# Moving the first MLP block's first two token tiles from PE transposes to the DRAM-and-VectorE transpose path

A Trainium2 kernel in raw Bass, reviewed for correctness before it was run.

## The reference

~~~python
import numpy as np
import jax
import jax.numpy as jnp
def _softmax(x, axis=-1):
    return jax.nn.softmax(x, axis=axis)
def _gelu(x):
    return jax.nn.gelu(x, approximate=True)
def _silu(x):
    return jax.nn.silu(x)
def _sigmoid(x):
    return jax.nn.sigmoid(x)
def _layernorm(x, axis=-1, eps=1e-05):
    m = jnp.mean(x, axis=axis, keepdims=True)
    v = jnp.var(x, axis=axis, keepdims=True)
    return (x - m) / jnp.sqrt(v + eps)
def _scatter_add(tgt, idx, src, axis=0):
    return tgt.at[idx].add(src)
def _segment_sum(src, seg, n):
    return jax.ops.segment_sum(src, seg, n)
kernel_name = 'mk_flamingo_gated_d1_seqx_r4_55e778'
def setup_inputs(seed: int=0):
    np.random.seed(seed)
    _w = jnp.asarray
    def _rec_inputs():
        import jax
        import jax.numpy as jnp
        _rk = jax.random.key(seed)
        x = -0.000125 + 0.9999 * jax.random.normal(jax.random.fold_in(_rk, 1), (4, 512, 512), jnp.float32)
        _lenS = 512 - jax.random.randint(jax.random.fold_in(_rk, 7), (4,), 0, max(1, 512 // 4) + 1, jnp.int32)
        _lenS2 = 512 - jax.random.randint(jax.random.fold_in(_rk, 8), (4,), 0, max(1, 512 // 4) + 1, jnp.int32)
        itok_BxS_13_99985 = jax.random.randint(jax.random.fold_in(_rk, 11), (4, 512), 13, 99986, jnp.int32)
        _ctx_2048P = jax.random.normal(jax.random.fold_in(_rk, 12), (4, 16, 512), jnp.float32)
        _ctx_2048c = jax.random.dirichlet(jax.random.fold_in(_rk, 512), 0.3 * jnp.ones((16,), jnp.float32), (4, 512))
        _ctx_2048t = jnp.einsum('bsk,bkd->bsd', _ctx_2048c, _ctx_2048P)
        _ctx_2048t = _ctx_2048t * jax.lax.rsqrt(jnp.mean(jnp.square(_ctx_2048t)) + 1e-12) * 0.953939
        ctx_2048 = 6.82029e-06 + 0.0200006 * (_ctx_2048t + 0.3 * jax.random.normal(jax.random.fold_in(_rk, 612), (4, 512, 512), jnp.float32))
        _g = jax.random.normal(jax.random.fold_in(_rk, 9001), (2, 1), jnp.float32)
        _g = jnp.sign(_g) * jnp.maximum(jnp.abs(_g), 1.0) + (_g == 0) * 1.0
        g_xattn = _g[0]
        g_ffn = _g[1]
        return (x, itok_BxS_13_99985, ctx_2048, g_xattn, g_ffn)
    x, itok_BxS_13_99985, ctx_2048, g_xattn, g_ffn = _rec_inputs()
    def _L0_xattn_setup():
        import jax, jax.numpy as jnp
        import numpy as np
        B, S, D = (4, 1024, 512)
        E = 4
        F = 2048 // E
        VOCAB = 25000
        key = jax.random.key(seed)
        k1, k2, k3, k4, k5 = jax.random.split(key, 5)
        hidden_states = jax.random.normal(k1, (B, S, D), dtype=jnp.float32)
        token_ids = jax.random.randint(k2, (B, S), 0, VOCAB, dtype=jnp.int64)
        Wg = jax.random.normal(k3, (E, F, D), dtype=jnp.float32) * 0.02
        Wu = jax.random.normal(k4, (E, F, D), dtype=jnp.float32) * 0.02
        Wd = jax.random.normal(k5, (E, D, F), dtype=jnp.float32) * 0.02
        return {'hidden_states': hidden_states, 'token_ids': token_ids, 'Wg': Wg, 'Wu': Wu, 'Wd': Wd}
    _L0_xattn_all = _L0_xattn_setup()
    _L0_xattn_in = {k: v for k, v in _L0_xattn_all.items() if k in ()}
    del _L0_xattn_all
    def _L0_ffn_setup():
        import jax, jax.numpy as jnp
        import numpy as np
        HIDDEN = 512
        INTER = 1408
        B, S = (2, 512)
        def _ternary(key, shape):
            return jax.random.randint(key, shape, -1, 2).astype(jnp.float32)
        key = jax.random.key(seed)
        ks = jax.random.split(key, 7)
        x = jax.random.normal(ks[0], (B, S, HIDDEN), dtype=jnp.float32)
        gate_w = _ternary(ks[1], (INTER, HIDDEN))
        up_w = _ternary(ks[2], (INTER, HIDDEN))
        down_w = _ternary(ks[3], (HIDDEN, INTER))
        gate_s = jax.random.uniform(ks[4], (INTER,), minval=0.01, maxval=0.1, dtype=jnp.float32)
        up_s = jax.random.uniform(ks[5], (INTER,), minval=0.01, maxval=0.1, dtype=jnp.float32)
        down_s = jax.random.uniform(ks[6], (HIDDEN,), minval=0.01, maxval=0.1, dtype=jnp.float32)
        return {'x': x, 'gate_w': gate_w, 'up_w': up_w, 'down_w': down_w, 'gate_s': gate_s, 'up_s': up_s, 'down_s': down_s}
    _L0_ffn_all = _L0_ffn_setup()
    _L0_ffn_in = {k: v for k, v in _L0_ffn_all.items() if k in ('gate_w', 'up_w', 'down_w', 'gate_s', 'up_s', 'down_s')}
    del _L0_ffn_all
    return {'x': x, 'itok_BxS_13_99985': itok_BxS_13_99985, 'ctx_2048': ctx_2048, 'g_xattn': g_xattn, 'g_ffn': g_ffn, 'L0_ffn_gate_w': _L0_ffn_in['gate_w'], 'L0_ffn_up_w': _L0_ffn_in['up_w'], 'L0_ffn_down_w': _L0_ffn_in['down_w'], 'L0_ffn_gate_s': _L0_ffn_in['gate_s'], 'L0_ffn_up_s': _L0_ffn_in['up_s'], 'L0_ffn_down_s': _L0_ffn_in['down_s']}
def reference(x, itok_BxS_13_99985, ctx_2048, g_xattn, g_ffn, L0_ffn_gate_w, L0_ffn_up_w, L0_ffn_down_w, L0_ffn_gate_s, L0_ffn_up_s, L0_ffn_down_s):
    import jax
    import jax.numpy as jnp
    def _L0_xattn_ref(hidden_states, token_ids, Wg, Wu, Wd):
        import jax, jax.numpy as jnp
        import numpy as np
        B, S, D = (4, 1024, 512)
        E = 4
        F = 2048 // E
        VOCAB = 25000
        tokens_per_expert = VOCAB // E
        tid = jnp.clip(token_ids, 0, VOCAB - 1)
        expert_ids = jnp.minimum(tid // tokens_per_expert, E - 1)
        out = jnp.zeros_like(hidden_states)
        for e in range(E):
            g = jax.nn.silu(jnp.einsum('bsd,fd->bsf', hidden_states, Wg[e]))
            u = jnp.einsum('bsd,fd->bsf', hidden_states, Wu[e])
            y = jnp.einsum('bsf,df->bsd', g * u, Wd[e])
            out = jnp.where((expert_ids == e)[..., None], y, out)
        return out
    def _L0_ffn_ref(x, gate_w, up_w, down_w, gate_s, up_s, down_s):
        import jax, jax.numpy as jnp
        import numpy as np
        HIDDEN = 512
        INTER = 1408
        B, S = (2, 512)
        def _ternary(key, shape):
            return jax.random.randint(key, shape, -1, 2).astype(jnp.float32)
        b, s, h = x.shape
        xf = x.reshape(b * s, h)
        g = jnp.einsum('th,ih->ti', xf, gate_w) * gate_s
        u = jnp.einsum('th,ih->ti', xf, up_w) * up_s
        hdn = jax.nn.silu(g) * u
        out = jnp.einsum('ti,hi->th', hdn, down_w) * down_s
        return out.reshape(b, s, -1)
    x = x + jnp.tanh(g_xattn[0]) * _L0_xattn_ref(_layernorm(x, axis=-1), itok_BxS_13_99985, ctx_2048, ctx_2048, ctx_2048)
    x = x + jnp.tanh(g_ffn[0]) * _L0_ffn_ref(_layernorm(x, axis=-1), L0_ffn_gate_w, L0_ffn_up_w, L0_ffn_down_w, L0_ffn_gate_s, L0_ffn_up_s, L0_ffn_down_s)
    return x
_drawn_inputs = setup_inputs
def setup_inputs(seed=0):
    import zlib
    import numpy as np
    out = dict(_drawn_inputs(seed))
    spreads = {}
    factors = {}
    for name, (base, spread) in spreads.items():
        noise = np.random.default_rng([zlib.crc32(name.encode()), seed]).standard_normal(out[name].shape)
        drawn = base * np.exp(spread * noise) if base else spread * noise
        out[name] = jnp.asarray(drawn.astype(out[name].dtype))
    for name, factor in factors.items():
        out[name] = (out[name] * factor).astype(out[name].dtype)
    return out
~~~

## The kernel before

This version passed the check below.

Parts that the change does not touch are left out, as marked.

~~~python
from contextlib import ExitStack
import concourse.bass as bass
from concourse import mybir
from concourse.bass import ds
F32 = mybir.dt.float32
F32R = mybir.dt.float32r
FP16 = mybir.dt.float16
I32 = mybir.dt.int32
U32 = mybir.dt.uint32
U16 = mybir.dt.uint16
ALU = mybir.AluOpType
ACT = mybir.ActivationFunctionType
AX = mybir.AxisListType.X
P = 128
TOKENS = 2048
D = 512
KC = D // P
EXPERTS = 4
VOCAB = 25000
PER_EXPERT = VOCAB // EXPERTS
TILES = TOKENS // P
STEPS = TILES + EXPERTS - 1
CT = TOKENS // P
INTER = 1408
IC = INTER // P
BLOCK = 4
BLOCKS = TILES // BLOCK
PIECE = INTER // 2
PIECES = 2 * KC * 2
RING = 8
NEAR = 6
ROWS = NEAR + BLOCK
WIDE = D + 16
ROUND = 1.5 * 2 ** 30
CHECKS = PIECES + IC
STATS_AT = 10
PIECES_AT = 2
NORM_AT = 14
WEIGHTS_BEHIND = {2: 4, 3: 5, 7: 6, 9: 7}
PACKED = 15
EPS = 1e-5
PASSES = [(0, 0), (1, 0), (0, 1)]
CTX_WORDS = EXPERTS * KC * 2 * D
XBUF_WORDS = BLOCK * 2 * D
PREP_AT = {5: 0, 6: 1, 7: 2, 8: 3}
TURN_AT = {c + 2: t for c, t in PREP_AT.items()}
ON_PE = 7
AHEAD = STEPS - ON_PE
TURNED = AHEAD + TILES - BLOCK
QUADS = 4
ON_POOL = [(1, 2), (1, 3), (2, 0), (2, 1), (2, 2), (3, 0), (3, 1)]
ON_VECTOR = [(e, c) for e in range(EXPERTS) for c in range(KC) if (e, c) not in ON_POOL]
HALF = D // 2
def ring_slot(k):
    return (k + 2) % RING
def row_slot(b, t):
    return t + NEAR * ((b + 1) % 2)
def down_slot(c):
    return 2 + (c + 3) % 4
def build(nc, x, ids, ctxT, g_x, g_f, guT, dwT, gate_s, up_s, down_s, out):
    scratch = nc.dram_tensor("x1_rows", [2 * TOKENS + STEPS * P, WIDE], F32).ap()
    ctx_v = ctxT.rearrange("e (c p) f -> e p c f", p=P)
    turned = nc.dram_tensor("turned_rows", [TURNED, QUADS, P, P], F32).ap()
# ... lines 64 to 66 left out
    with ExitStack() as ctx:
        def sb(name, shape, dt):
            return ctx.enter_context(nc.sbuf_tensor(name, shape, dt))
        def psum(name):
            return ctx.enter_context(nc.psum_tensor(name, [P, D], F32))
        def sem(name):
            return ctx.enter_context(nc.semaphore(name))
# ... lines 74 to 98 left out
        sidx = sb("sidx", [P, STEPS], U32)
        tiles = sb("tiles", [1, 2, STEPS], I32)
        packed = sb("packed", [1, 2], I32)
        inow = sb("inow", [P, 1], U32)
        hp = [nc.alloc_sbuf_tensor_at(f"hp{n}", [P, 2, D], F32R, offset=at) for n, at in enumerate(
            (parts_base, parts_base + 2 * D * 4, work_base + IC * 2 * D * 4))]
        spare = work_base + (CTX_WORDS + XBUF_WORDS // 2) * 4
        down_junk = nc.alloc_sbuf_tensor_at("down_junk", [P, D], FP16, offset=work_base + (CTX_WORDS + 6 * D + WIDE) * 4)
        checked = nc.alloc_sbuf_tensor_at("checked", [P, 2, D], F32, offset=spare)
        xq0 = nc.alloc_sbuf_tensor_at("xq0", [P, D], F32, offset=work_base + (CTX_WORDS + 2 * D) * 4)
        xt0 = nc.alloc_sbuf_tensor_at("xt0", [P, D], F32, offset=work_base + (CTX_WORDS + 3 * D) * 4)
        far = nc.alloc_sbuf_tensor_at("far", [P, RING - NEAR, 6 * D], F32, offset=work_base + CTX_WORDS * 4)
        wraw = nc.alloc_sbuf_tensor_at("wraw", [P, 2 * KC, 2, INTER], F32, offset=wgu_base)
        wgu_bytes = 2 * KC * 2 * INTER * 4
        ctx_in_bytes = EXPERTS * KC * D * 4
        ctx_in = nc.alloc_sbuf_tensor_at("ctx_in", [P, EXPERTS, KC, D], F32,
                                         offset=wgu_base + wgu_bytes - ctx_in_bytes)
        route_at = [wgu_base + 3 * 2 * INTER * 4]
        def rt(name, shape, dt):
            count = 1
            for n in shape[1:]:
                count *= n
            at = route_at[0]
            route_at[0] = (at + count * (2 if dt == FP16 else 4) + 31) // 32 * 32
            assert route_at[0] <= wgu_base + wgu_bytes - ctx_in_bytes
            return nc.alloc_sbuf_tensor_at(name, shape, dt, offset=at)
        ids_i = rt("ids_i", [P, CT], I32)
        bound = rt("bound", [P, EXPERTS - 1, CT], I32)
# ... lines 127 to 178 left out
        def up_ps(i):
            return (bank[1], bank[7])[i]
        def xbuf(b):
            base = CTX_WORDS - XBUF_WORDS * (b % 2)
            return work[:, ds(base, XBUF_WORDS)]
        def xpart(b, u, s):
            base = CTX_WORDS - XBUF_WORDS * (b % 2)
            return work[:, ds(base + (2 * u + s) * D, D)]
        def tile_x(s):
            return parts[:, s, :]
        def tile_h(s):
            return parts[:, 2 + s, :]
        def every_fourth(a, c):
            return a[:, :].rearrange("p (q c) -> p c q", c=KC)[:, c, :]
        def quarter_rows(expert=False):
            return xq0[:, :] if expert else rows[:, NEAR - 2, 0:D]
        def turned_x(expert=False):
            return xt0[:, :] if expert else rows[:, NEAR - 1, 0:D]
        def ctx_w(e, c, s):
            return work[:, ds(e * (KC * 2 * D) + (c * 2 + s) * D, D)]
        def down_w(c, s):
            return work[:, (c * 2 + s) * D:(c * 2 + s + 1) * D]
        names = """ids_in small_in consts route_pe route_sb route_step tables_ready low_ready first_ready
            row_landed w_hi w_lo down_hi down_lo rows_a rows_b
            bn_parts bn_mv var_ready rstd_ready xn_ready xt_done xhi_ready xlo_ready
            bn0_parts bn0_mv var0_ready rstd0_ready xn0_ready xt0_done xhi0_ready xlo0_ready
            z_done y_done silu_ready h_ready ht_done early_index early_row xn_out xq_in xt_ready hhi_ready hlo_ready u_done rows_ready
            scaled gates_ready dsb_ready ctx_hi ctx_lo out_stored  held
            check_landed sums_done checks_done loose_step loose_ready loose_counted flag_ready
            acc_done table_loaded first_half xt_half xhi_half pads token_in pool_ctx_lo""".split()
        S = {n: sem(n) for n in names}
        slot_landed = [sem(f"slot_landed{n}") for n in range(RING)]
        ctx_landed = [sem(f"ctx_landed{e}") for e in range(EXPERTS)]
        down_landed = [sem(f"down_landed{n}") for n in range(4)]
        stored = [sem(f"stored{n}") for n in range(2)]
        last_stored = [sem(f"last_stored{t}") for t in range(BLOCK)]
        def tile_stored(k):
            return stored[k % 2], 16 * (k // 2 + 1)
        def hold(eng):
            eng.sem_inc(S["held"])
        block = ctx.enter_context(nc.Block(no_gpsimd_drain=True))
        @block.sync
        def _(sp):
# ... lines 222 to 227 left out
            for s, src in enumerate((gate_s, up_s)):
                sp.dma_start(gs[:, s, :], src).then_inc(S["small_in"], 16)
            sp.wait_ge(S["table_loaded"], 1)
            for s, src in enumerate((g_x, g_f)):
                sp.dma_start(gg[:, s:s + 1], src.partition_broadcast(P)).then_inc(S["small_in"], 16)
# ... lines 233 to 254 left out
            def load_half(b, half_):
                t = BLOCK * b + 2 * half_
                at = row_slot(b, 2 * half_)
                if b == 0:
                    for k in range(t + EXPERTS - 1, t + EXPERTS + 1):
                        sp.wait_ge(*tile_stored(k))
                sp.dma_start(rows[:, at:at + 2, :], x1_v[:, t:t + 2, :])\
                  .then_inc((S["rows_a"], S["rows_b"])[half_], 16)
# ... lines 263 to 267 left out
            def turn_rows(n):
                sp.wait_ge(S["xn_ready"], n + ON_PE + 1)
                sp.dma_start(turned[n].rearrange("i p c -> p i c"),
                             (tmp if n < AHEAD else xn)[:, :].rearrange("p (i c) -> p i c", i=QUADS))\
                  .then_inc(S["xn_out"], 16)
                if n < AHEAD:
                    loads_between(n)
                sp.wait_ge(S["xn_out"], 16 * (n + 1))
                if n:
                    sp.wait_ge(S["xt_ready"], n)
                sp.dma_start(quarter_rows(n < AHEAD),
                             turned[n].rearrange("i (a g) c -> (i a) (g c)", g=QUADS)).then_inc(S["xq_in"], 16)
            for n in range(AHEAD):
                turn_rows(n)
                if n == 3:
                    sp.wait_ge(S["ctx_lo"], len(ON_VECTOR))
                    sp.wait_ge(S["pool_ctx_lo"], len(ON_POOL))
                if n in WEIGHTS_BEHIND:
                    weight_row(WEIGHTS_BEHIND[n])
            for c in range(IC):
                if c < 4:
                    sp.wait_ge(*tile_stored((11, 16, 17, 18)[c]))
                else:
                    sp.wait_ge(S["down_lo"], c - 3)
                sp.dma_start(rows[:, down_slot(c), 0:D], dw_v[c]).then_inc(down_landed[c % 4], 16)
            sp.wait_ge(S["down_lo"], IC)
            for b in range(1, BLOCKS):
                if b > 1:
                    sp.wait_ge(S["out_stored"], 16 * BLOCK * (b - 1))
                load_half(b, 0)
                load_half(b, 1)
                for t in range(BLOCK):
                    turn_rows(AHEAD + BLOCK * (b - 1) + t)
            sp.wait_ge(S["out_stored"], 16 * BLOCK * (BLOCKS - 1))
            for t in range(BLOCK):
                sp.wait_ge(last_stored[t], 16)
        @block.gpsimd
        def _(pool):
            exact = dict(allow_small_or_imprecise_dtypes=True)
            pool.memset(half[:, :], -0.5).then_inc(S["consts"], 1)
            pool.iota(bound[:, :, :], pattern=[[PER_EXPERT, EXPERTS - 1], [0, CT]], base=PER_EXPERT,
# ... lines 309 to 338 left out
            def store(k):
                pool.indirect_dma_start(
                    scratch, bass.IndirectOffsetOnAxis(ap=sidx[:, k:k + 1], axis=0),
                    ring_rows(k)[:, 0, :], None).then_inc(stored[k % 2], 16)
            def ctx_lo(n_from, n_to):
                for n in range(n_from, n_to):
                    e, c = ON_POOL[n]
                    pool.wait_ge(S["ctx_hi"], KC * e + c + 1)
                    pool.tensor_tensor(ctx_w(e, c, 1), ctx_in[:, e, c, :], ctx_w(e, c, 0).bitcast(F32),
                                       ALU.subtract).then_inc(S["pool_ctx_lo"], 1)
            def token_in(k, count=1):
                pool.tensor_copy(ring_rows(k, count)[:, :, D:D + 1].bitcast(U32),
                                 gidx[:, k:k + count].unsqueeze(2))\
                    .then_inc(S["token_in"], count)
            def inverse_std(m):
                pool.wait_ge(S["var_ready"], m + 1)
# ... lines 355 to 362 left out
            pool.indirect_dma_start(
                far[0:16, ring_slot(5) - NEAR, 0:D], None, x,
                bass.IndirectOffsetOnAxis(ap=inow[0:16, 0:1], axis=0)).then_inc(S["early_row"], 16)
            pool.memset(rows[:, 0:NEAR, D:WIDE], 0.0).then_inc(S["pads"], 1)
            pool.memset(far[:, :, D:WIDE], 0.0).then_inc(S["pads"], 1)
            pool.wait_ge(S["first_ready"], 1)
            gather(0)
# ... lines 370 to 373 left out
            gather(3)
            pool.wait_ge(S["pads"], 2)
            token_in(0, 4)
            token_in(4, 2)
# ... lines 378 to 386 left out
            gather(5)
            pool.wait_ge(S["token_in"], 6)
            pool.wait_ge(S["tables_ready"], 3)
            pool.wait_ge(S["rows_ready"], 1)
# ... lines 391 to 394 left out
            for k in range(2, STEPS + 1):
# ... lines 396 to 401 left out
                if k > 2:
                    pool.wait_ge(*tile_stored(k - 3))
                if k + 5 < STEPS:
                    gather(k + 5)
                    token_in(k + 5)
                pool.wait_ge(S["token_in"], k)
                pool.wait_ge(S["rows_ready"], k)
                store(k - 1)
            for b in range(BLOCKS):
# ... lines 411 to 413 left out
                for u in range(BLOCK):
                    n, t = BLOCK * b + u, (u + 2) % BLOCK
                    pool.wait_ge(S["rows_ready"], STEPS + n + 1)
                    if b + 1 < BLOCKS:
                        if n:
                            pool.wait_ge(S["out_stored"], 16 * n)
                        done = S["out_stored"]
                    else:
                        done = last_stored[t]
                    pool.indirect_dma_start(
                        out, bass.IndirectOffsetOnAxis(ap=token_of(b, t), axis=0),
                        rows[:, row_slot(b, t), 0:D], None).then_inc(done, 16)
        @block.scalar
        def _(act):
            act.wait_ge(S["consts"], 1)
            act.activation(gg[:, 0:1], half[:, :], ACT.Silu).then_inc(S["table_loaded"], 1)
            def ctx_hi(e, chunks=range(KC)):
                act.wait_ge(ctx_landed[e], 16)
                for c in chunks:
                    act.activation(ctx_w(e, c, 0), ctx_in[:, e, c, :], ACT.Copy).then_inc(S["ctx_hi"], 1)
            def x_hi(k):
                act.wait_ge(S["xt_done"], k + 1)
                act.activation(tile_x(0), xt_ps[:, :], ACT.Copy).then_inc(S["xhi_ready"], 1)
            def first_x_hi(t):
                act.wait_ge(S["xt0_done"], t + 1)
                act.activation(xpart(0, (t + 2) % BLOCK, 0), bank[2 + t][:, :], ACT.Copy)\
                   .then_inc(S["xhi0_ready"], 1)
            def turned_hi(k):
                act.wait_ge(S["xt_ready"], k - (ON_PE - 1))
                act.activation(tile_x(0), turned_x(True), ACT.Copy).then_inc(S["xhi_ready"], 1)
            def next_x_hi(b, t):
                act.wait_ge(S["xt_ready"], AHEAD + BLOCK * (b - 1) + t + 1)
                act.activation(xpart(b, (t + 2) % BLOCK, 0), turned_x(), ACT.Copy)\
                   .then_inc(S["xhi_ready"], 1)
            def h_hi(k):
                act.wait_ge(S["ht_done"], k + 1)
                act.activation(tile_h(0), ht_ps[:, :], ACT.Copy).then_inc(S["hhi_ready"], 1)
            def silu(k):
                act.wait_ge(S["z_done"], k + 1)
                act.activation(sh[:, :], z_ps[:, :], ACT.Silu).then_inc(S["silu_ready"], 1)
            def weight_hi(q):
                act.wait_ge(S["row_landed"], act.snap(16 * (q // 2 + 1)))
                hold(act)
                at = ds(q % 2 * PIECE, PIECE)
                act.activation(wgu[:, ds(q // 2, 1), 0, at], wraw[:, ds(q // 2, 1), 1, at], ACT.Copy)\
                   .then_inc(S["w_hi"], 1)
# ... lines 460 to 491 left out
            ctx_hi(3)
            def step(k, on_pe=False):
                h_hi(k - 1)
                weight_hi(k - PIECES_AT)
                weight_check(k - PIECES_AT)
                silu(k)
                if on_pe:
                    x_hi(k + 1)
                else:
                    turned_hi(k + 1)
            with act.Fori(PIECES_AT, ON_PE - 1) as k:
                step(k, on_pe=True)
                down_check(k - PIECES_AT)
            with act.Fori(ON_PE - 1, IC + PIECES_AT) as k:
                step(k)
                down_check(k - PIECES_AT)
            for k in range(IC + PIECES_AT, 15):
                step(k)
            step(15)
            first_x_hi(0)
            step(16)
            act.wait_ge(*tile_stored(13))
            first_x_hi(1)
            h_hi(16)
            weight_hi(15)
            weight_check(15)
            silu(17)
            turned_hi(18)
            h_hi(17)
            first_x_hi(2)
            first_x_hi(3)
            silu(18)
            act.wait_ge(S["y_done"], STEPS - 1)
            h_hi(18)
            def down_hi(c):
                act.wait_ge(down_landed[c % 4], 16 * (c // 4 + 1))
                act.activation(down_w(c, 0), rows[:, down_slot(c), 0:D], ACT.Copy).then_inc(S["down_hi"], 1)
            def chunk(b, c, turns=False):
                n = STEPS + IC * b + c
                act.wait_ge(S["hlo_ready"], n)
                act.wait_ge(S["z_done"], n + 1)
                act.activation(sh[:, :], g_ps[:, :], ACT.Silu, scale=gs[:, 0, c:c + 1])\
                   .then_inc(S["silu_ready"], 1)
                if turns:
                    next_x_hi(b + 1, TURN_AT[c])
                act.wait_ge(S["h_ready"], n + 1)
                act.activation(hslot(c)[:, 0, :], sh[:, :], ACT.Copy).then_inc(S["hhi_ready"], 1)
            def end_half(e):
                n = STEPS + IC * (BLOCKS - 1) + IC - 2
# ... lines 541 to 546 left out
                act.activation(hslot(c)[:, 0, token_half(i)], sh[:, part], ACT.Copy)\
                   .then_inc(S["hhi_ready"], 1)
            def mlp_block(b, first=False, last=False):
                for c in range(IC - 2 if last else IC):
                    chunk(b, c, turns=c in TURN_AT and not last)
# ... lines 552 to 561 left out
        def _(dve):
# ... lines 563 to 616 left out
            dve.wait_ge(S["route_pe"], 3)
            dve.tensor_copy(gidx[:, 0:1], bank[4][:, 0:1]).then_inc(S["first_ready"], 1)
            dve.tensor_tensor(in_tile[:, 0, :, :], is_high[:, :, :], over_tile(token), ALU.mult)
            dve.tensor_tensor(in_tile[:, 1, :, :], is_high[:, :, :], over_tile(rank_up), ALU.mult)\
# ... lines 621 to 662 left out
            def norm(m):
# ... lines 664 to 668 left out
                if m > ON_PE:
                    dve.wait_ge(S["xn_out"], 16 * (m - ON_PE))
                elif 0 < m < ON_PE:
                    dve.wait_ge(S["xt_done"], m)
                dve.tensor_scalar(x_out, x_in, mv[:, 0, 0:1], rstd[:, 0:1],
                                  ALU.subtract, ALU.mult).then_inc(S["xn_ready"], 1)
            def first_stats(t):
                if t % 2 == 0:
                    dve.wait_ge((S["rows_a"], S["rows_b"])[t // 2], 16)
                dve.bn_stats(bn[:, 1, :], rows[:, row_slot(0, t), 0:D]).then_inc(S["bn0_parts"], 1)
                dve.wait_ge(S["bn0_parts"], t + 1)
                dve.bn_aggr(mv[:, 1 + t, :], bn[:, 1, :]).then_inc(S["bn0_mv"], 1)
                dve.wait_ge(S["bn0_mv"], t + 1)
                dve.tensor_scalar(ve[:, 1 + t:2 + t], mv[:, 1 + t, 1:2], EPS, None, ALU.add)\
                   .then_inc(S["var0_ready"], 1)
            def first_norm(t):
                if t == 0:
                    dve.wait_ge(S["rstd0_ready"], 1)
                elif t < BLOCK - 1:
                    dve.wait_ge(S["xt0_done"], t)
                else:
                    dve.wait_ge(S["xn_out"], 16 * AHEAD)
                dve.tensor_scalar((xn, tmp)[t // (BLOCK - 1)][:, :], rows[:, row_slot(0, t), 0:D],
                                  mv[:, 1 + t, 0:1], rstd[:, 1 + t:2 + t],
                                  ALU.subtract, ALU.mult).then_inc(S["xn0_ready"], 1)
            def x_lo(k):
                dve.wait_ge(S["xhi_ready"], k + 1)
                dve.tensor_tensor(tile_x(1), xt_ps[:, :], tile_x(0).bitcast(F32), ALU.subtract)\
                   .then_inc(S["xlo_ready"], 1)
            def first_x_lo(t):
                u = (t + 2) % BLOCK
                dve.wait_ge(S["xhi0_ready"], t + 1)
                dve.tensor_tensor(xpart(0, u, 1), bank[2 + t][:, :], xpart(0, u, 0).bitcast(F32),
                                  ALU.subtract).then_inc(S["xlo0_ready"], 1)
            def landed(k):
                dve.wait_ge(slot_landed[ring_slot(k)], 16 * (k // RING + 1))
            def hidden(k):
                dve.wait_ge(S["silu_ready"], k + 1)
                dve.tensor_tensor(sh[:, :], z_ps[:, :], sh[:, :], ALU.mult).then_inc(S["h_ready"], 1)
            def h_lo(k):
                dve.wait_ge(S["hhi_ready"], k + 1)
                dve.tensor_tensor(tile_h(1), ht_ps[:, :], tile_h(0).bitcast(F32), ALU.subtract)\
                   .then_inc(S["hlo_ready"], 1)
            def update(k):
                row = ring_rows(k)[:, :, 0:D]
                dve.wait_ge(S["y_done"], k + 1)
                dve.scalar_tensor_tensor(out=row, in0=y_ps[:, :].unsqueeze(1), scalar=tg[:, 0:1], in1=row,
                                         op0=ALU.mult, op1=ALU.add).then_inc(S["rows_ready"], 1)
            def turn(n, expert):
                dve.wait_ge(S["xq_in"], 16 * (n + 1))
                dve.wait_ge(S["xlo_ready"], n + ON_PE)
                order = "p (g h b) -> p g h b" if expert else "p (g b h) -> p g h b"
                dve.transpose(turned_x(expert).rearrange("p (h a g) -> p g h a", h=KC, g=QUADS),
                              quarter_rows(expert).rearrange(order, g=QUADS, h=KC))\
                   .then_inc(S["xt_ready"], 1)
            def turned_lo(k):
                dve.wait_ge(S["xhi_ready"], k + 1)
                dve.tensor_tensor(tile_x(1), turned_x(True), tile_x(0).bitcast(F32), ALU.subtract)\
                   .then_inc(S["xlo_ready"], 1)
            def step_on_pe(k):
                h_lo(k - 1)
                norm(k + 1)
                landed(k + 2)
                stats(k + 2, ring_rows(k + 2)[:, :, 0:D])
                hidden(k)
                x_lo(k + 1)
                if k == ON_PE - 3:
                    norm(k + 2)
                    landed(k + 3)
                    stats(k + 3, ring_rows(k + 3)[:, :, 0:D])
                update(k - 1)
                if k == ON_PE - 3:
                    norm(k + 3)
            def last_on_pe(k):
# ... lines 743 to 748 left out
                update(k - 1)
            def step(k, block_row=None):
                h_lo(k - 1)
                if k >= ON_PE:
# ... lines 753 to 808 left out
            stats(4, ring_rows(4)[:, :, 0:D])
            update(1)
            ctx_lo(7, 9)
            norm(4)
            h_lo(2)
            hidden(3)
            x_lo(4)
            landed(5)
            stats(5, ring_rows(5)[:, :, 0:D])
            update(2)
            for k in range(EXPERTS, ON_PE - 2):
                step_on_pe(k)
            last_on_pe(ON_PE - 2)
            for k in range(ON_PE - 1, 14):
                step(k, k - STATS_AT if k >= STATS_AT else None)
            step(14)
            first_norm(0)
            step(15)
            first_norm(1)
            first_x_lo(0)
            step(16)
            first_x_lo(1)
            h_lo(16)
            turn(18 - ON_PE, True)
            dve.wait_ge(S["sums_done"], PIECES + 1)
            dve.wait_ge(S["checks_done"], IC + 1)
            dve.tensor_reduce(loose[:, 0:1], lo_sums[:, :], AX, ALU.add).then_inc(S["loose_step"], 1)
            dve.wait_ge(S["loose_step"], 1)
            dve.tensor_scalar(loose[:, 1:2], loose[:, 0:1], 0.0, None, ALU.not_equal)\
               .then_inc(S["loose_ready"], 1)
            first_norm(2)
            hidden(17)
            turned_lo(18)
            first_norm(3)
            dve.wait_ge(S["loose_counted"], 1)
            dve.tensor_scalar(flag[:, :], bank[5][0:1, 0:1], 0.0, None, ALU.is_lt)\
               .then_inc(S["flag_ready"], 1)
            update(16)
            h_lo(17)
            first_x_lo(2)
            first_x_lo(3)
            hidden(18)
            update(17)
            h_lo(18)
            update(18)
            def weight_lo(c):
                at = slice(c * P, (c + 1) * P)
                dve.tensor_tensor(wgu[:, :, 1, at], wraw[:, :, 1, at], wgu[:, :, 0, at].bitcast(F32),
                                  ALU.subtract).then_inc(S["w_lo"], 1)
            def down_lo(c):
                dve.wait_ge(S["down_hi"], c + 1)
                dve.tensor_tensor(down_w(c, 1), rows[:, down_slot(c), 0:D], down_w(c, 0).bitcast(F32),
                                  ALU.subtract).then_inc(S["down_lo"], 1)
            def product(b, c):
# ... lines 863 to 888 left out
            def next_norm(b, t):
                n = AHEAD + BLOCK * (b - 1) + t
                dve.wait_ge(S["rstd_ready"], n + ON_PE + 1)
                dve.wait_ge(S["xn_out"], 16 * n)
                dve.tensor_scalar(xn[:, :], rows[:, ds(row_slot(b, t), 1), 0:D], mv[:, 0, 0:1], rstd[:, 0:1],
# ... lines 894 to 901 left out
            def scale(b, u):
                n = BLOCK * b + u
                buf = (tmp, xn)[u % 2]
                dve.wait_ge(S["acc_done"], n + 1)
                if u >= 2:
                    dve.wait_ge(S["rows_ready"], STEPS + n - 1)
# ... lines 908 to 915 left out
            def finish(b):
                dve.wait_ge(S["dsb_ready"], 1)
                dve.wait_ge(S["rows_ready"], STEPS + BLOCK * b)
                for u in range(0, BLOCK, 2):
# ... lines 920 to 922 left out
                    add(b, u + 1)
            def mlp_block(b, first=False, last=False):
                for c in range(IC - 2 if last else IC):
                    if c in PREP_AT and not last:
# ... lines 927 to 929 left out
                    if c in TURN_AT and not last:
                        next_turn(b + 1, TURN_AT[c])
                    if c in PREP_AT and not last:
                        next_norm(b + 1, PREP_AT[c])
                    if c in TURN_AT and not last:
                        next_x_lo(b + 1, TURN_AT[c])
                    product(b, c)
                    if first and c + 1 < IC:
                        weight_lo(c + 1)
                    product_lo(b, c)
                    if first:
                        for d in range(3 * c, min(3 * c + 3, IC)):
                            down_lo(d)
                    if first and c == IC - 1:
                        dve.tensor_scalar(dsb[:, :], dsb[:, :], tg[:, 1:2], None, ALU.mult)\
                           .then_inc(S["dsb_ready"], 1)
                    if c == 0 and not first:
                        finish(b - 1)
            dve.sem_inc(S["scaled"], BLOCK)
            dve.wait_ge(S["xt0_done"], BLOCK)
            weight_lo(0)
            mlp_block(0, first=True)
            with dve.Fori(1, BLOCKS - 1) as b:
                mlp_block(b)
            mlp_block(BLOCKS - 1, last=True)
            for i in range(2):
                end_half(2 * i)
                end_half(2 * i + 1)
                for u in range(2 * i, 2 * i + 2):
                    scale(BLOCKS - 1, u)
                    add(BLOCKS - 1, u)
        @block.tensor
        def _(pe):
            def per_expert(first):
                return seen[:, first:first + (EXPERTS - 1) * CT + 1:CT].unsqueeze(1).to_broadcast([P, 2, EXPERTS])
            counts = bank[2][:, 0:2 * EXPERTS].rearrange("p (a e) -> p a e", a=2)
            pe.wait_ge(S["consts"], 8)
            pe.matmul(counts, ones16[:, :], half_tile[:, :, :], start=True, stop=False)
# ... lines 968 to 972 left out
            pe.matmul(counts, minus16[:, :], per_expert(0), start=False, stop=False)
            pe.matmul(counts, ones16[:, :], per_expert(CT), start=False, stop=True).then_inc(S["route_pe"], 1)
            pe.matmul(so_far, ones16[:, :], seen[:, 1:], start=False, stop=True).then_inc(S["route_pe"], 1)
            for c in range(CT):
                if c % (CT // 2) == 0:
# ... lines 978 to 986 left out
            mm.then_inc(S["route_pe"], 1)
            def first_turn_x(t):
                pe.wait_ge(S["xn0_ready"], t + 1)
                for c in range(KC):
                    mm = pe.transpose(bank[2 + t][:, c * P:(c + 1) * P],
                                      every_fourth((xn, tmp)[t // (BLOCK - 1)], c), ident[:, :])
                mm.then_inc(S["xt0_done"], 1)
            def turn_x(m):
                pe.wait_ge(S["xn_ready"], m + 1)
# ... lines 996 to 1000 left out
            def ctx_low_ready(e, c):
                made, sem = (ON_POOL, "pool_ctx_lo") if (e, c) in ON_POOL else (ON_VECTOR, "ctx_lo")
                return S[sem], made.index((e, c)) + 1
            def expert_product(out_ps, part, e, hi_ready, lo_ready, ctx_of=None, half_ready=None):
                last = len(PASSES) * KC - 1
                for n in range(last + 1):
# ... lines 1007 to 1013 left out
                    if n >= 2 * KC and ctx_of is not None:
                        pe.wait_ge(*ctx_low_ready(ctx_of, c))
                    mm = pe.matmul(out_ps[:, :], part(s)[:, c * P:(c + 1) * P], ctx_w(e, c, w),
                                   start=n == 0, stop=n == last)
                return mm
            def expert(k):
                return pe.value_load(tiles[0:1, 0, ds(k, 1)], min_val=0, max_val=EXPERTS - 1)
            def first_product(k, e=None, ctx_of=None, half_ready=None):
                e = expert(k) if e is None else e
                expert_product(z_ps, tile_x, e, (S["xhi_ready"], k + 1),
                               (S["xlo_ready"], k + 1), ctx_of, half_ready).then_inc(S["z_done"], 1)
            def turn_h(k):
                pe.wait_ge(S["h_ready"], k + 1)
                for c in range(KC):
                    mm = pe.transpose(ht_ps[:, c * P:(c + 1) * P], sh[:, c * P:(c + 1) * P], ident[:, :])
                mm.then_inc(S["ht_done"], 1)
            def second_product(k, tiles_done=1, e=None):
                e = expert(k) if e is None else e
                if not isinstance(k, int) or k:
# ... lines 1033 to 1035 left out
            def keep_busy(count):
                for _ in range(count):
                    pe.matmul(bank[3][:, :], ones16[:, :],
                              minus_j[:, :, :].rearrange("p j c -> p (j c)")[:, 0:D], start=True, stop=True)
            keep_busy(11)
            for c in range(KC):
                pe.wait_ge(S[("first_half", "xn_ready")[c // 2]], 1)
                mm = pe.transpose((xt_ps, ht_ps)[c // 2][:, c * P:(c + 1) * P], xn[:, c * P:(c + 1) * P], ident[:, :])
                if c == 1:
                    mm.then_inc(S["xt_half"], 1)
            mm.then_inc(S["xt_done"], 1)
            keep_busy(2)
            first_product(0, 0, ctx_of=0, half_ready=(S["xhi_half"], 1))
            turn_x(1)
            pe.wait_ge(S["tables_ready"], 2)
            these, ones_before = [pe.value_load(packed[0:1, i:i + 1], min_val=0, max_val=4 ** PACKED - 1)
                                  for i in range(2)]
            turn_h(0)
            def expert_step(k, e=None, e_before=None, ctx_of=None, first=None, turns=False):
                first_product(k, e, ctx_of)
                if turns:
                    turn_x(k + 1)
                second_product(k - 1, e=e_before)
                if first is not None:
                    first_turn_x(first)
                turn_h(k)
            def experts_at(k):
                by = pe.snap(2 * (k - 1))
                return [pe.snap((word >> by) & (EXPERTS - 1), min_val=0, max_val=EXPERTS - 1)
                        for word in (these, ones_before)]
            for k in range(1, EXPERTS):
                expert_step(k, *experts_at(k), ctx_of=k, turns=True)
            with pe.Fori(EXPERTS, ON_PE - 1) as k:
                expert_step(k, *experts_at(k), turns=True)
            with pe.Fori(ON_PE - 1, 15) as k:
                expert_step(k, *experts_at(k))
            expert_step(15, *experts_at(15), first=0)
            expert_step(16, first=1)
            e_17 = expert(17)
            no_18 = pe.value_load(tiles[0:1, 1, STEPS - 1:STEPS], min_val=0, max_val=1)
            first_product(17, e_17)
            second_product(16)
            pe.wait_ge(S["loose_ready"], 1)
            pe.matmul(bank[5][0:1, 0:1], loose[:, 1:2], half[:, :], start=True, stop=True)\
              .then_inc(S["loose_counted"], 1)
            turn_h(17)
            first_turn_x(2)
            pe.wait_ge(S["flag_ready"], 1)
            first_turn_x(3)
            has_lo = pe.value_load(flag[0:1, 0:1], min_val=0, max_val=1)
            with pe.If(no_18 > 0):
# ... lines 1087 to 1091 left out
            with pe.Else():
# ... lines 1093 to 1095 left out
                second_product(18)
            def inner_product(out_ps, b, row, c, passes, tiles=slice(0, BLOCK), lo_ready=None):
                last = len(passes) * KC - 1
                for n in range(last + 1):
# ... lines 1100 to 1110 left out
            def down_tile(c, u, passes):
# ... lines 1112 to 1115 left out
                if c == IC - 1:
                    mm.then_inc(S["acc_done"], 1)
            def down_product(b, c, passes):
                pe.wait_ge(S["hlo_ready"], STEPS + IC * b + c + 1)
# ... lines 1120 to 1184 left out
def kernel(x, itok_BxS_13_99985, ctx_2048, g_xattn, g_ffn, L0_ffn_gate_w, L0_ffn_up_w,
# ... lines 1186 to 1204 left out
    args = [nc.dram_tensor(n, a.shape, mybir.dt.from_np(a.dtype), kind="ExternalInput").ap()
            for n, a in arrays.items()]
    out = nc.dram_tensor("out", (TOKENS, D), F32, kind="ExternalOutput").ap()
# ... lines 1208 to 1211 left out
~~~

## The change

The first MLP block needs its four normalized token tiles transposed. Until now TensorE did all four, in the middle of the last expert steps. Tiles 0 and 1 now take the route that later tiles already use: SP writes `xn` to `turned`, reads it back in quarter-row order, and VectorE finishes with 32x32 transposes into a new buffer `xt1`. This frees TensorE during steps 15 and 16, while tiles 2 and 3 stay on the PE path. Three new semaphores, `xb_out`, `xb_in` and `xb_ready`, sequence the new route.

~~~diff
--- before.py
+++ after.py
@@ -45,9 +45,10 @@
 PREP_AT = {5: 0, 6: 1, 7: 2, 8: 3}
 TURN_AT = {c + 2: t for c, t in PREP_AT.items()}
 ON_PE = 7
 AHEAD = STEPS - ON_PE
-TURNED = AHEAD + TILES - BLOCK
+FIRST_TURNED = 2
+TURNED = AHEAD + TILES - BLOCK + FIRST_TURNED
 QUADS = 4
 ON_POOL = [(1, 2), (1, 3), (2, 0), (2, 1), (2, 2), (3, 0), (3, 1)]
 ON_VECTOR = [(e, c) for e in range(EXPERTS) for c in range(KC) if (e, c) not in ON_POOL]
 HALF = D // 2
@@ -107,8 +108,9 @@
         checked = nc.alloc_sbuf_tensor_at("checked", [P, 2, D], F32, offset=spare)
         xq0 = nc.alloc_sbuf_tensor_at("xq0", [P, D], F32, offset=work_base + (CTX_WORDS + 2 * D) * 4)
         xt0 = nc.alloc_sbuf_tensor_at("xt0", [P, D], F32, offset=work_base + (CTX_WORDS + 3 * D) * 4)
         far = nc.alloc_sbuf_tensor_at("far", [P, RING - NEAR, 6 * D], F32, offset=work_base + CTX_WORDS * 4)
+        xt1 = nc.alloc_sbuf_tensor_at("xt1", [P, D], F32, offset=work_base + (CTX_WORDS + D) * 4)
         wraw = nc.alloc_sbuf_tensor_at("wraw", [P, 2 * KC, 2, INTER], F32, offset=wgu_base)
         wgu_bytes = 2 * KC * 2 * INTER * 4
         ctx_in_bytes = EXPERTS * KC * D * 4
         ctx_in = nc.alloc_sbuf_tensor_at("ctx_in", [P, EXPERTS, KC, D], F32,
@@ -193,8 +195,10 @@
         def quarter_rows(expert=False):
             return xq0[:, :] if expert else rows[:, NEAR - 2, 0:D]
         def turned_x(expert=False):
             return xt0[:, :] if expert else rows[:, NEAR - 1, 0:D]
+        def first_x(t):
+            return xt1[:, :] if t < FIRST_TURNED else bank[2 + t][:, :]
         def ctx_w(e, c, s):
             return work[:, ds(e * (KC * 2 * D) + (c * 2 + s) * D, D)]
         def down_w(c, s):
             return work[:, (c * 2 + s) * D:(c * 2 + s + 1) * D]
@@ -204,9 +208,9 @@
             bn0_parts bn0_mv var0_ready rstd0_ready xn0_ready xt0_done xhi0_ready xlo0_ready
             z_done y_done silu_ready h_ready ht_done early_index early_row xn_out xq_in xt_ready hhi_ready hlo_ready u_done rows_ready
             scaled gates_ready dsb_ready ctx_hi ctx_lo out_stored  held
             check_landed sums_done checks_done loose_step loose_ready loose_counted flag_ready
-            acc_done table_loaded first_half xt_half xhi_half pads token_in pool_ctx_lo""".split()
+            acc_done xb_out xb_in xb_ready table_loaded first_half xt_half xhi_half pads token_in pool_ctx_lo""".split()
         S = {n: sem(n) for n in names}
         slot_landed = [sem(f"slot_landed{n}") for n in range(RING)]
         ctx_landed = [sem(f"ctx_landed{e}") for e in range(EXPERTS)]
         down_landed = [sem(f"down_landed{n}") for n in range(4)]
@@ -276,16 +280,32 @@
                 if n:
                     sp.wait_ge(S["xt_ready"], n)
                 sp.dma_start(quarter_rows(n < AHEAD),
                              turned[n].rearrange("i (a g) c -> (i a) (g c)", g=QUADS)).then_inc(S["xq_in"], 16)
+            def first_rows(t):
+                at = TURNED - FIRST_TURNED + t
+                sp.wait_ge(S["xn0_ready"], t + 1)
+                sp.dma_start(turned[at].rearrange("i p c -> p i c"),
+                             xn[:, :].rearrange("p (i c) -> p i c", i=QUADS)).then_inc(S["xb_out"], 16)
+                sp.wait_ge(S["xb_out"], 16 * (t + 1))
+                if t:
+                    sp.wait_ge(S["xb_ready"], t)
+                else:
+                    sp.wait_ge(*tile_stored(11))
+                sp.dma_start(rows[:, NEAR - 1, 0:D], turned[at].rearrange("i (a g) c -> (i a) (g c)", g=QUADS))\
+                  .then_inc(S["xb_in"], 16)
             for n in range(AHEAD):
                 turn_rows(n)
+                if n >= AHEAD - FIRST_TURNED:
+                    first_rows(n - AHEAD + FIRST_TURNED)
                 if n == 3:
                     sp.wait_ge(S["ctx_lo"], len(ON_VECTOR))
                     sp.wait_ge(S["pool_ctx_lo"], len(ON_POOL))
                 if n in WEIGHTS_BEHIND:
                     weight_row(WEIGHTS_BEHIND[n])
             for c in range(IC):
+                if c == 0:
+                    sp.wait_ge(S["xb_ready"], FIRST_TURNED)
                 if c < 4:
                     sp.wait_ge(*tile_stored((11, 16, 17, 18)[c]))
                 else:
                     sp.wait_ge(S["down_lo"], c - 3)
@@ -434,10 +454,13 @@
             def x_hi(k):
                 act.wait_ge(S["xt_done"], k + 1)
                 act.activation(tile_x(0), xt_ps[:, :], ACT.Copy).then_inc(S["xhi_ready"], 1)
             def first_x_hi(t):
-                act.wait_ge(S["xt0_done"], t + 1)
-                act.activation(xpart(0, (t + 2) % BLOCK, 0), bank[2 + t][:, :], ACT.Copy)\
+                if t < FIRST_TURNED:
+                    act.wait_ge(S["xb_ready"], t + 1)
+                else:
+                    act.wait_ge(S["xt0_done"], t + 1 - FIRST_TURNED)
+                act.activation(xpart(0, (t + 2) % BLOCK, 0), first_x(t), ACT.Copy)\
                    .then_inc(S["xhi0_ready"], 1)
             def turned_hi(k):
                 act.wait_ge(S["xt_ready"], k - (ON_PE - 1))
                 act.activation(tile_x(0), turned_x(True), ACT.Copy).then_inc(S["xhi_ready"], 1)
@@ -507,17 +530,17 @@
                 down_check(k - PIECES_AT)
             for k in range(IC + PIECES_AT, 15):
                 step(k)
             step(15)
-            first_x_hi(0)
             step(16)
             act.wait_ge(*tile_stored(13))
-            first_x_hi(1)
+            first_x_hi(0)
             h_hi(16)
             weight_hi(15)
             weight_check(15)
             silu(17)
             turned_hi(18)
+            first_x_hi(1)
             h_hi(17)
             first_x_hi(2)
             first_x_hi(3)
             silu(18)
@@ -684,9 +707,9 @@
             def first_norm(t):
                 if t == 0:
                     dve.wait_ge(S["rstd0_ready"], 1)
                 elif t < BLOCK - 1:
-                    dve.wait_ge(S["xt0_done"], t)
+                    dve.wait_ge(S["xb_out"], 16 * t)
                 else:
                     dve.wait_ge(S["xn_out"], 16 * AHEAD)
                 dve.tensor_scalar((xn, tmp)[t // (BLOCK - 1)][:, :], rows[:, row_slot(0, t), 0:D],
                                   mv[:, 1 + t, 0:1], rstd[:, 1 + t:2 + t],
@@ -697,9 +720,9 @@
                    .then_inc(S["xlo_ready"], 1)
             def first_x_lo(t):
                 u = (t + 2) % BLOCK
                 dve.wait_ge(S["xhi0_ready"], t + 1)
-                dve.tensor_tensor(xpart(0, u, 1), bank[2 + t][:, :], xpart(0, u, 0).bitcast(F32),
+                dve.tensor_tensor(xpart(0, u, 1), first_x(t), xpart(0, u, 0).bitcast(F32),
                                   ALU.subtract).then_inc(S["xlo0_ready"], 1)
             def landed(k):
                 dve.wait_ge(slot_landed[ring_slot(k)], 16 * (k // RING + 1))
             def hidden(k):
@@ -720,8 +743,17 @@
                 order = "p (g h b) -> p g h b" if expert else "p (g b h) -> p g h b"
                 dve.transpose(turned_x(expert).rearrange("p (h a g) -> p g h a", h=KC, g=QUADS),
                               quarter_rows(expert).rearrange(order, g=QUADS, h=KC))\
                    .then_inc(S["xt_ready"], 1)
+            def turn_first(t):
+                dve.wait_ge(S["xb_in"], 16 * (t + 1))
+                if t:
+                    dve.wait_ge(S["xlo0_ready"], t)
+                else:
+                    dve.wait_ge(*tile_stored(12))
+                dve.transpose(xt1[:, :].rearrange("p (h a g) -> p g h a", h=KC, g=QUADS),
+                              rows[:, NEAR - 1, 0:D].rearrange("p (g b h) -> p g h b", g=QUADS, h=KC))\
+                   .then_inc(S["xb_ready"], 1)
             def turned_lo(k):
                 dve.wait_ge(S["xhi_ready"], k + 1)
                 dve.tensor_tensor(tile_x(1), turned_x(True), tile_x(0).bitcast(F32), ALU.subtract)\
                    .then_inc(S["xlo_ready"], 1)
@@ -824,13 +856,17 @@
             step(14)
             first_norm(0)
             step(15)
             first_norm(1)
-            first_x_lo(0)
-            step(16)
-            first_x_lo(1)
+            h_lo(15)
+            turn(17 - ON_PE, True)
+            hidden(16)
+            turned_lo(17)
+            turn_first(0)
+            update(15)
             h_lo(16)
             turn(18 - ON_PE, True)
+            first_x_lo(0)
             dve.wait_ge(S["sums_done"], PIECES + 1)
             dve.wait_ge(S["checks_done"], IC + 1)
             dve.tensor_reduce(loose[:, 0:1], lo_sums[:, :], AX, ALU.add).then_inc(S["loose_step"], 1)
             dve.wait_ge(S["loose_step"], 1)
@@ -838,13 +874,15 @@
                .then_inc(S["loose_ready"], 1)
             first_norm(2)
             hidden(17)
             turned_lo(18)
+            turn_first(1)
             first_norm(3)
             dve.wait_ge(S["loose_counted"], 1)
             dve.tensor_scalar(flag[:, :], bank[5][0:1, 0:1], 0.0, None, ALU.is_lt)\
                .then_inc(S["flag_ready"], 1)
             update(16)
+            first_x_lo(1)
             h_lo(17)
             first_x_lo(2)
             first_x_lo(3)
             hidden(18)
@@ -945,9 +983,9 @@
                            .then_inc(S["dsb_ready"], 1)
                     if c == 0 and not first:
                         finish(b - 1)
             dve.sem_inc(S["scaled"], BLOCK)
-            dve.wait_ge(S["xt0_done"], BLOCK)
+            dve.wait_ge(S["xt0_done"], BLOCK - FIRST_TURNED)
             weight_lo(0)
             mlp_block(0, first=True)
             with dve.Fori(1, BLOCKS - 1) as b:
                 mlp_block(b)
@@ -1050,15 +1088,13 @@
             pe.wait_ge(S["tables_ready"], 2)
             these, ones_before = [pe.value_load(packed[0:1, i:i + 1], min_val=0, max_val=4 ** PACKED - 1)
                                   for i in range(2)]
             turn_h(0)
-            def expert_step(k, e=None, e_before=None, ctx_of=None, first=None, turns=False):
+            def expert_step(k, e=None, e_before=None, ctx_of=None, turns=False):
                 first_product(k, e, ctx_of)
                 if turns:
                     turn_x(k + 1)
                 second_product(k - 1, e=e_before)
-                if first is not None:
-                    first_turn_x(first)
                 turn_h(k)
             def experts_at(k):
                 by = pe.snap(2 * (k - 1))
                 return [pe.snap((word >> by) & (EXPERTS - 1), min_val=0, max_val=EXPERTS - 1)
@@ -1068,10 +1104,10 @@
             with pe.Fori(EXPERTS, ON_PE - 1) as k:
                 expert_step(k, *experts_at(k), turns=True)
             with pe.Fori(ON_PE - 1, 15) as k:
                 expert_step(k, *experts_at(k))
-            expert_step(15, *experts_at(15), first=0)
-            expert_step(16, first=1)
+            expert_step(15, *experts_at(15))
+            expert_step(16)
             e_17 = expert(17)
             no_18 = pe.value_load(tiles[0:1, 1, STEPS - 1:STEPS], min_val=0, max_val=1)
             first_product(17, e_17)
             second_product(16)
~~~

## The check

The check is the build for the chip, then a run in the instruction-level simulator with its race detector on. The run must end, and the outputs must be finite and agree with the reference within bounds. The ways it can end:

A. it passes
B. a data race: two accesses to the same memory (SBUF, PSUM or DRAM) that nothing orders, a PSUM bank conflict among them
C. a semaphore race: a wait that different increments can meet, or an increment or clear that is not ordered with a wait and can change what the wait sees
D. deadlock or hang: instructions wait on each other for ever, whether the build finds the cycle, the simulator stops, or the run times out
E. NaN or inf turns up in an output or on the way
F. wrong values: finite, but they differ from the reference by more than the check allows
G. a read of memory that was never written or still holds another tile's data, or an access out of bounds
H. the build refuses the kernel: no space, an operand or instruction that the hardware rules do not allow, or a check of the builder such as low-precision accumulation
I. the chip stops the program with an error

## The review, before the run

**Placement of `xt1`.** Offsets below are words past `CTX_WORDS`.
- `xt1` covers 512..1024. Ring slot 6 covers 0..528 because `WIDE` is 528, so 16 pad and token words overlap.
- Slot 6 serves k = 4 and 12. `turn_first(0)` has `dve.wait_ge(*tile_stored(12))`, so the last store from that slot has finished.
- `xq0` (1024..1536), `xt0` (1536..2048), `checked` (2048..3072) and `down_junk` (3600..3856) do not overlap `xt1`.
- The output buffer of `weight_check` is in omitted lines. If it lay in 528..1024, `weight_check(15)` would collide with `xt1`.

**Staging row `rows[:, 5]`.**
- Slot 5 last serves k = 11, and SP waits `tile_stored(11)` before the first read-back.
- The second read-back waits `xb_ready` 1.
- `down_slot(0)` is also 5, and `if c == 0: sp.wait_ge(S["xb_ready"], FIRST_TURNED)` protects it.

**`xn` and `tmp`.**
- `first_norm(1)` and `first_norm(2)` wait `xb_out` 16 and 32, so each outgoing DMA has read `xn` before it is rewritten.
- `first_norm(3)` writes `tmp` after `xn_out` 192.
- The PE read of `xn` for tile 2 is covered before the MLP by `xt0_done` 2.

**DRAM.** `TURNED` is 26. The new tiles use entries 24 and 25, and the later blocks end at 12 + 8 + 3 = 23. Each read-back follows its own `xb_out` wait.

**Semaphores.**
- `xb_out` and `xb_in` each receive two increments of 16. The second DMA is issued only after the first wait is met, so partial increments cannot mix.
- `xt0_done` now totals 2. ACT waits 1 and 2, and DVE waits `BLOCK - FIRST_TURNED`.
- Stores of one parity are serialized by Pool, so the `tile_stored(12)` threshold is unambiguous.

**Deadlock trace.**
- SP runs `turn_rows(10)`, `first_rows(0)`, `turn_rows(11)`, `first_rows(1)`.
- `turn_rows(10)` needs `turn(9)`, which falls in DVE step 15. `first_rows(0)` then lets `first_norm(1)` go.
- `turn_rows(11)` needs `turn(10)`, which now stands directly after `first_norm(1)` and `h_lo(15)`.
- ACT's `first_x_hi(0)` needs `turn_first(0)`, which needs `turned_hi(17)` from ACT step 16, already issued.
- `first_x_hi(1)` follows `turned_hi(18)`, which is what DVE needs to reach `turn_first(1)`.
- PE's `second_product(16)` needs `h_lo(16)`, which needs `h_hi(16)`, which stands behind `first_x_hi(0)`. That chain closes without a cycle.

**Layout.** The staging row holds `[32i+a, 128g+c] = xn[4a+g, 128i+c]`. With `c = 4b+h`, the transpose gives `xt1[32i+b, 128h+4a+g] = xn[4a+g, 4(32i+b)+h]`. That equals the `every_fourth` layout of the PE route, and the hi/lo split is unchanged.

**Same-engine ordering.** RAW on `xt1` is closed: `first_x_lo(t)` waits `xhi0_ready`, which ACT raises only after `xb_ready`. Reuse by `turn_first(1)` waits `xlo0_ready` 1.

**Least trusted place.** `first_x_lo(2)` writes `xpart(0, 0, 1)`, which is exactly `xt1`.
- ACT's read is ordered through `xhi0_ready` 3.
- VectorE's own read in `first_x_lo(1)` is ordered only by program order, with `h_lo(17)` between. No wait proves that it completed.
- Elsewhere the code guards such reuse, as `turn` does with `xlo_ready` and `scale` with `rows_ready`.
- The older overlay, `turned_lo(18)` on `xt0` and then `first_x_lo(3)`, is ordered indirectly through `first_norm(3)`.
- VectorE is in order, and the Trainium skill's VectorE page describes a drain before the next op starts and reports staleness only for read-after-write. The hazard should be harmless unless the detector demands a semaphore for same-engine WAR.

PSUM: tiles 2 and 3 keep banks 4 and 5, and the bank 5 flag handshake is unchanged.

Chances: A 0.51, B 0.33, C 0.02, D 0.05, E 0.01, F 0.03, G 0.02, H 0.02, I 0.01.

Forecast: A.

## The result

The version failed with a data race.

~~~text
RaceCondition: Single-core race (core 0)
WRITE(work) without proper synchronization with prior op READ(xt1_57) which is DVE instruction #231, but this WRITE is only synchronized with DVE instructions through #227.
Prior Instruction I-1779 : DVE TensorTensor wait:S[xhi0_ready]>=2 out=[dt.float32r@work_set+19968:[[20480, 128], [1, 512]]] in=[dt.float32@xt1_57_set:[[512, 128], [1, 512]], dt.float32@work_set+19456:[[20480, 128], [1, 512]]] op=AluOpType.subtract  update:S[xlo0_ready]++1
Current Instruction I-1783 : DVE TensorTensor wait:S[xhi0_ready]>=3 out=[dt.float32r@work_set+16896:[[20480, 128], [1, 512]]] in=[dt.float32@bank4_set:[[512, 128], [1, 512]], dt.float32@work_set+16384:[[20480, 128], [1, 512]]] op=AluOpType.subtract  update:S[xlo0_ready]++1
~~~

## The repair

A later version passed the same check. Against the failing version:

~~~diff
--- before.py
+++ after.py
@@ -715,18 +715,20 @@
                                   mv[:, 1 + t, 0:1], rstd[:, 1 + t:2 + t],
                                   ALU.subtract, ALU.mult).then_inc(S["xn0_ready"], 1)
             def x_lo(k):
                 dve.wait_ge(S["xhi_ready"], k + 1)
                 dve.tensor_tensor(tile_x(1), xt_ps[:, :], tile_x(0).bitcast(F32), ALU.subtract)\
                    .then_inc(S["xlo_ready"], 1)
             def first_x_lo(t):
                 u = (t + 2) % BLOCK
                 dve.wait_ge(S["xhi0_ready"], t + 1)
+                if t == FIRST_TURNED:
+                    dve.wait_ge(S["xlo0_ready"], t)
                 dve.tensor_tensor(xpart(0, u, 1), first_x(t), xpart(0, u, 0).bitcast(F32),
                                   ALU.subtract).then_inc(S["xlo0_ready"], 1)
             def landed(k):
                 dve.wait_ge(slot_landed[ring_slot(k)], 16 * (k // RING + 1))
             def hidden(k):
                 dve.wait_ge(S["silu_ready"], k + 1)
                 dve.tensor_tensor(sh[:, :], z_ps[:, :], sh[:, :], ALU.mult).then_inc(S["h_ready"], 1)
             def h_lo(k):
                 dve.wait_ge(S["hhi_ready"], k + 1)
~~~

## Why

**The fault.** `xt1` is not free-standing memory. It is laid over `work` at word `CTX_WORDS + D`. `CTX_WORDS` is 4·4·2·512 = 16384, so `xt1` starts at word 16896.

The block-0 operand buffer occupies the same area. `xpart(0, u, s)` starts at 16384 + (2u + s)·512. For t = 2, `first_x_lo` takes u = (2 + 2) % 4 = 0 and writes `xpart(0, 0, 1)`, which is words 16896 to 17408. That is all of `xt1`.

For t = 1 the same function reads `first_x(1)`, which after the change is `xt1`. Before the change that operand was `bank[2 + t]` in PSUM, so the two calls had no memory in common. The change moved the source of one call onto the destination of a later one.

**The two instructions.**
- The prior one waits `S[xhi0_ready]>=2` and reads `work_set+19456`, so it is `first_x_lo(1)`: u = 3, and 16384 + 6·512 = 19456.
- The current one waits `S[xhi0_ready]>=3` and writes `work_set+16896`, so it is `first_x_lo(2)`.

**Why nothing orders them.** The VectorE order is `turn_first(1)`, `first_norm(3)`, the `flag` operation, `update(16)`, `first_x_lo(1)`, `h_lo(17)`, `first_x_lo(2)`. Both of the last two wait only on ScalarE signals.

Before raising `hhi_ready` 18 and `xhi0_ready` 3, ScalarE has passed `act.wait_ge(S["xb_ready"], t + 1)` in `first_x_hi(1)`. That proves `turn_first(1)` complete. Its `xt0_done` 1 wait adds nothing later, because PE does `first_turn_x(2)` before it waits for `flag_ready`. No engine waits for `xlo0_ready` 2 before the write.

If each compute operation takes one number, counting back four from #231 puts `turn_first(1)` at #227. That is exactly the message's "only synchronized with DVE instructions through #227". The message does not name #227, so this is an inference, but it agrees with the waits.

**ScalarE's read is not the problem.** `first_x_hi(1)` also reads `xt1`, and `xhi0_ready` 3 covers it.

**The repair.** It adds one wait to `first_x_lo`:

`if t == FIRST_TURNED:` / `dve.wait_ge(S["xlo0_ready"], t)`

`FIRST_TURNED` is 2. `xlo0_ready` rises by one per `first_x_lo`, so the value 2 means t = 0 and t = 1 have both completed. The overwrite therefore starts only after the read of `xt1` has ended. This is a real ordering edge on the conflicting pair, so it cures the fault and does not merely hide it. It cannot deadlock, because both producers precede it on the same engine.

Calls for t = 0, 1 and 3 are unchanged. The earlier reuse of `xt1`, by `turn_first(1)`, already had `dve.wait_ge(S["xlo0_ready"], t)`. The rest of the change stands untouched in the version that passed: `TURNED`, the DRAM entries, `xb_out`, `xb_in`, and the waits on `tile_stored`.

**Not settled.** No chip run is shown. No run shows wrong values from the unguarded version.

## On a chip

Probably only the checker objects. The Trainium skill's VectorE page describes a drain after every operation but adds that a next operation which is not held starts earlier; by its model nothing holds this write, since the operands here all start at partition 0. It reports staleness for reads after writes, and gives no measurement for a later instruction's write after a read; here `h_lo(17)` also lies between the two. That page also says this drain is no data-visibility fence, so safety on a chip is an inference and not run.

## The review in hindsight

The review named the exact cause but chose another letter. Its "Least trusted place" says that `first_x_lo(2)` writes exactly `xt1`, that `first_x_lo(1)` reads it "only by program order", and that "No wait proves that it completed." All three statements match the tool's message.

The step that went wrong is the closing one: "The hazard should be harmless unless the detector demands a semaphore for same-engine WAR." It answered whether hardware would suffer and left the detector's rule open, while the check asks whether something orders the two accesses.

The code already indicated the answer. `turn` waits `xlo_ready` before it overwrites a buffer that VectorE itself had read, and the new `turn_first(1)` waits `xlo0_ready` 1 for the same reason on this very buffer. The review cited the first kind of guard and, in its same-engine paragraph, the second.

It also found that the older overlay on `xt0` was closed by a chain through `first_norm(3)`. Looking for the same kind of chain after `first_x_lo(1)` finds none: the only VectorE operation between it and the write is `h_lo(17)`, and no signal raised by either reaches `first_x_lo(2)`. An open pair on overlaid SBUF, in a kernel that guards its neighbours, deserved the forecast B and not 0.33.

## What to carry to other kernels

When an operand moves from PSUM or a private buffer into an overlay, compute its word range and list every later writer of that range, including later calls of the same helper. For each reader and later writer, also when both are on one engine, find a wait or an explicit drain that proves the read complete, directly or through another engine; the race detector here did not accept program order. If one reuse of a buffer carries a wait, check that every other reuse is ordered too, by a wait or an explicit drain, directly or through a chain.
